# A change to a kernel

A Trainium2 kernel in raw Bass. Each change is traced through the code before it is run; then its result is given, and at the end why.

## The inputs

From the reference program:

~~~python
kernel_name = 'mk_conv_seq_d4_conv_nhwc256_r2_38a86e'
~~~

The reference program's inputs, by name, type and shape:

~~~text
x: float32 [64, 32, 32, 128]
L0_conv_w1: float32 [256, 256]
L0_conv_b1: float32 [256]
L0_conv_w2: float32 [256]
L0_conv_b2: float32 []
L0_conv_w_y: float32 [128]
L1_conv_Wq: float32 [128, 16]
L1_conv_bq: float32 [16]
L1_conv_Wk: float32 [128, 16]
L1_conv_bk: float32 [16]
L1_conv_Wv: float32 [128, 128]
L1_conv_bv: float32 [128]
L1_conv_gamma: float32 []
L2_conv_wq: float32 [128, 16]
L2_conv_bq: float32 [16]
L2_conv_wk: float32 [128, 16]
L2_conv_bk: float32 [16]
L2_conv_wv: float32 [128, 128]
L2_conv_bv: float32 [128]
L3_conv_w1: float32 [256, 256]
L3_conv_b1: float32 [256]
L3_conv_w2: float32 [256]
L3_conv_b2: float32 []
L3_conv_w_y: float32 [128]
~~~

## The kernel

This version passes the check below.

~~~python
from contextlib import ExitStack
import numpy as np
import concourse.bass as bass
from concourse import mybir
F32 = mybir.dt.float32
F32R = mybir.dt.float32r
ALU = mybir.AluOpType
ACT = mybir.ActivationFunctionType
AX_X = mybir.AxisListType.X
P = 128
SIDE = 32
CELLS = SIDE * SIDE
BATCH = 64
HID = 256
DQK = 16
BANK = 512
def spiral_path():
    cy = cx = SIDE // 2
    path, seen = [], set()
    def visit(ring, y, x):
        if 0 <= y < SIDE and 0 <= x < SIDE and (y, x) not in seen:
            seen.add((y, x))
            path.append((ring, y, x))
    visit(0, cy, cx)
    for r in range(1, SIDE // 2 + 1):
        top, bottom, left, right = cy - r, cy + r, cx - r, cx + r
        for x in range(left, right + 1):
            visit(r, top, x)
        for y in range(top + 1, bottom + 1):
            visit(r, y, right)
        for x in range(right - 1, left - 1, -1):
            visit(r, bottom, x)
        for y in range(bottom - 1, top, -1):
            visit(r, y, left)
    return path
LATE, OLD, NEW, STEP = range(4)
def neighbours(y, x):
    near = ((y - 1, x), (y + 1, x), (y, x - 1), (y, x + 1))
    return [(a, b) for a, b in near if 0 <= a < SIDE and 0 <= b < SIDE]
def wavefront():
    path = spiral_path()
    rank = {(y, x): n for n, (_, y, x) in enumerate(path)}
    level, ring = {}, {}
    for n, (r, y, x) in enumerate(path):
        earlier = [level[c] for c in neighbours(y, x) if rank[c] < n]
        level[y, x] = max(earlier, default=-1 if (y, x) != (0, 0) else 0) + 1
        ring[y, x] = r
    order = sorted(level, key=lambda c: (level[c], ring[c]))
    at = {c: n for n, c in enumerate(order)}
    starts = [0]
    for n, c in enumerate(order):
        if level[c] == len(starts):
            starts.append(n)
    starts.append(CELLS)
    sums_late, sums_old, sums_new, steps, edges, last_read = [], [], [], [], [], [0] * CELLS
    for lv in range(len(starts) - 1):
        late_ops, old_ops, new_ops, step_ops, edge_runs = [], [], [], [], []
        def run(ops, key, n, a, b):
            if ops and ops[-1][0] == key:
                _, n0, k, a0, b0 = ops[-1]
                follows = all((s is None) == (s0 is None) and (s is None or s == s0 + k)
                              for s, s0 in ((a, a0), (b, b0)))
                if n == n0 + k and follows:
                    ops[-1] = (key, n0, k + 1, a0, b0)
                    return
            ops.append((key, n, 1, a, b))
        by_turn = {}
        ops = {LATE: late_ops, OLD: old_ops, NEW: new_ops}
        for n in range(starts[lv], starts[lv + 1]):
            c = order[n]
            near = neighbours(*c)
            late = sorted((at[d] for d in near if rank[d] > rank[c]), reverse=True)
            early = sorted(at[d] for d in near if rank[d] < rank[c])
            before = [a for a in early if rank[order[a]] == rank[c] - 1]
            early = [a for a in early if a not in before]
            assert all(level[order[a]] < lv for a in early + before)
            assert all(level[order[a]] > lv for a in late)
            for a in early + before:
                last_read[a] = max(last_read[a], lv)
            old = [a for a in early if level[order[a]] < lv - 1]
            new = [a for a in early if level[order[a]] == lv - 1] + before
            terms = ([(a, LATE, t) for t, a in enumerate(late)] + [(a, OLD, t) for t, a in enumerate(old)]
                     + [(a, NEW, t) for t, a in enumerate(new, 4 - len(new))])
            (a, kind, _), (b, kind_b, t) = terms[:2]
            assert kind != NEW
            by_turn.setdefault((kind_b, t), []).append((n, a, b))
            for a, kind, t in terms[2:]:
                by_turn.setdefault((kind, t), []).append((n, None, a))
            if len(near) < 4:
                run(edge_runs, len(near), n, None, None)
            for t, a in enumerate(new, 4 - len(new)):
                by_turn.setdefault((STEP, t), []).append((n, 4 / len(near), a))
        for (kind, turn), terms in sorted(by_turn.items()):
            for n, a, b in terms:
                if kind == STEP:
                    run(step_ops, (turn, a), n, None, b)
                else:
                    run(ops[kind], turn, n, a, b)
        sums_late.append([o[1:] for o in late_ops])
        sums_old.append([o[1:] for o in old_ops])
        sums_new.append([o[1:] for o in new_ops])
        steps.append([(n, k, b, factor) for (_, factor), n, k, _, b in step_ops])
        edges.append([(n, k, count) for count, n, k, _, _ in edge_runs])
    grid = np.array([y * SIDE + x for y, x in order])
    return grid, starts, sums_late, sums_old, sums_new, steps, edges, last_read
GRID, STARTS, SUMS_LATE, SUMS_OLD, SUMS_NEW, STEPS, EDGES, LAST_READ = wavefront()
LEVELS = len(STARTS) - 1
def chunk_levels():
    first = [0, 2]
    for lv in range(2, LEVELS):
        if STARTS[lv + 1] - STARTS[first[-1]] > CELLS // 8 and lv > first[-1]:
            first.append(lv)
    return first + [LEVELS]
CHUNKS = chunk_levels()
def positive(engine, semaphore, value):
    if not isinstance(value, int) or value > 0:
        engine.wait_ge(semaphore, value)
def scan_layer(nc, sems, tag, psum, src, dst, w1, b1, w2, b2, w_y):
    IMAGES = 32
    ROUNDS = BATCH // IMAGES
    HALVES = HID // P
    WIDE = max(b - a for a, b in zip(STARTS, STARTS[1:]))
    assert WIDE * IMAGES <= BANK
    NC = len(CHUNKS) - 1
    with ExitStack() as ctx:
        sb = lambda name, shape, dt=F32: ctx.enter_context(nc.sbuf_tensor(f"{tag}_{name}", shape, dt))
        sem = lambda name: sems.enter_context(nc.semaphore(f"{tag}_{name}"))
        x = sb("x", [P, IMAGES, CELLS])
        near = [sb(f"near{k}", [P, IMAGES, WIDE]) for k in range(2)]
        hidden = [sb(f"hidden{h}", [P, IMAGES, WIDE]) for h in range(HALVES)]
        w1_own = sb("w1_own", [P, HID])
        w1_near = sb("w1_near", [P, HID])
        w1_sum = sb("w1_sum", [P, HID])
        b1_col = sb("b1_col", [P, HALVES])
        w2_col = sb("w2_col", [P, HALVES])
        wy_rows = sb("wy_rows", [P, P])
        wy_col = sb("wy_col", [P, 1])
        b2_col = sb("b2_col", [P, 1])
        b2wy = sb("b2wy", [P, 1])
        w2wy = [sb(f"w2wy{h}", [P, P]) for h in range(HALVES)]
        pre = [[psum[k][:, h * BANK:(h + 1) * BANK] for h in range(HALVES)] for k in range(2)]
        step = [psum[2][:, k * BANK:(k + 1) * BANK] for k in range(2)]
        weights_in = sem("weights_in")
        weights_ready = sem("weights_ready")
        loaded = [sem(f"loaded{k}") for k in range(NC)]
        stored = [sem(f"stored{k}") for k in range(NC)]
        late_ready = sem("late_ready")
        near_turn = sem("near_turn")
        pre_ready = sem("pre_ready")
        tanh_ready = sem("tanh_ready")
        step_ready = sem("step_ready")
        updated = sem("updated")
        block = ctx.enter_context(nc.Block())
        def images(r):
            return slice(r * IMAGES, (r + 1) * IMAGES)
        def chunk(k):
            return slice(STARTS[CHUNKS[k]], STARTS[CHUNKS[k + 1]])
        def cells(t, lv):
            return t[:, :, 0:STARTS[lv + 1] - STARTS[lv]]
        def columns(t, lv, a=None, k=None):
            n = STARTS[lv + 1] - STARTS[lv]
            a, k = (0, n) if a is None else (a - STARTS[lv], k)
            return t[:, 0:IMAGES * n].rearrange("p (b n) -> p b n", b=IMAGES)[:, :, a:a + k]
        def late_count(lv):
            return sum(len(SUMS_LATE[v]) for v in range(lv))
        def turn_count(lv):
            return sum(len(kind[v]) for kind in (SUMS_OLD, SUMS_NEW, EDGES, STEPS) for v in range(lv))
        LATE_ROUND, TURN_ROUND = late_count(LEVELS), turn_count(LEVELS)
        assert turn_count(1) == 0
        def load(sp, r, k):
            sp.dma_start(x[:, :, chunk(k)], src[images(r), :, chunk(k)].rearrange("b c n -> c b n")
                         ).then_inc(loaded[k], 16)
        def reload(sp, r, k):
            sp.wait_ge(stored[k], 16 * (r + 1))
            sp.wait_ge(updated, r * LEVELS + max(max(LAST_READ[chunk(k)]) + 1, CHUNKS[k + 1]))
            load(sp, r + 1, k)
        @block.sync
        def _(sp):
            with nc.allow_non_contiguous_dma(reason="small weight columns"):
                for dram, tile in ((w1[0:P, :], w1_own[:]), (w1[P:2 * P, :], w1_near[:]),
                                   (b1.rearrange("(h p) -> p h", p=P), b1_col[:]),
                                   (w2.rearrange("(h p) -> p h", p=P), w2_col[:]),
                                   (w_y.rearrange("(a c) -> a c", a=1).to_broadcast([P, P]), wy_rows[:]),
                                   (w_y.rearrange("(c a) -> c a", a=1), wy_col[:]),
                                   (b2.to_broadcast([P, 1]), b2_col[:])):
                    sp.dma_start(tile, dram).then_inc(weights_in, 16)
                for k in range(NC):
                    load(sp, 0, k)
                for r in range(ROUNDS):
                    for k in range(NC):
                        sp.wait_ge(updated, r * LEVELS + CHUNKS[k + 1])
                        sp.dma_start(dst[images(r), :, chunk(k)].rearrange("b c n -> c b n"),
                                     x[:, :, chunk(k)]).then_inc(stored[k], 16)
                        if r + 1 < ROUNDS and k >= 2:
                            reload(sp, r, k - 1)
                    if r + 1 < ROUNDS:
                        reload(sp, r, NC - 1)
                        reload(sp, r, 0)
                for k in range(NC):
                    sp.wait_ge(stored[k], 16 * ROUNDS)
        @block.gpsimd
        def _(pool):
            with pool.Fori(0, ROUNDS) as r:
                for k in range(NC):
                    pool.wait_ge(loaded[k], 16 * (r + 1))
                for lv in range(LEVELS):
                    if lv >= 2:
                        pool.wait_ge(pre_ready, (r * LEVELS + lv - 1) * HALVES)
                    for n, (a, k, s0, s1) in enumerate(SUMS_LATE[lv]):
                        out = near[lv % 2][:, :, a - STARTS[lv]:a - STARTS[lv] + k]
                        if s0 is None:
                            pool.wait_ge(late_ready, r * LATE_ROUND + late_count(lv) + n)
                        in0 = out if s0 is None else x[:, :, s0:s0 + k]
                        nc.gpsimd.tensor_tensor(out, in0, x[:, :, s1:s1 + k], ALU.add).then_inc(late_ready, 1)
        @block.vector
        def _(dve):
            dve.wait_ge(weights_in, 16 * 7)
            nc.vector.tensor_scalar(w1_sum[:], w1_near[:], 0.25, None, ALU.mult).then_inc(weights_ready, 1)
            nc.vector.tensor_tensor(b2wy[:], b2_col[:], wy_col[:], ALU.mult).then_inc(weights_ready, 1)
            for h in range(HALVES):
                nc.vector.tensor_scalar(w2wy[h][:], wy_rows[:], w2_col[:, h:h + 1], None,
                                        ALU.mult).then_inc(weights_ready, 1)
            dve.wait_ge(weights_ready, 2 + HALVES)
            def sum_before_step(lv, r):
                dve.wait_ge(late_ready, r * LATE_ROUND + late_count(lv + 1))
                turn = r * TURN_ROUND + turn_count(lv)
                if SUMS_OLD[lv]:
                    dve.wait_ge(updated, r * LEVELS + lv - 1)
                n = 0
                for op in (*SUMS_OLD[lv], *SUMS_NEW[lv]):
                    a, k, s0, s1 = op
                    out = near[lv % 2][:, :, a - STARTS[lv]:a - STARTS[lv] + k]
                    if s0 is None and n > 0:
                        dve.wait_ge(near_turn, turn + n)
                    in0 = out if s0 is None else x[:, :, s0:s0 + k]
                    if n < len(SUMS_OLD[lv]):
                        nc.vector.tensor_tensor(out, in0, x[:, :, s1:s1 + k], ALU.add).then_inc(near_turn, 1)
                    else:
                        nc.vector.scalar_tensor_tensor(out, x[:, :, s1:s1 + k], b2wy[:], in0,
                                                       ALU.add, ALU.add).then_inc(near_turn, 1)
                    n += 1
                for a, k, count in EDGES[lv]:
                    out = near[lv % 2][:, :, a - STARTS[lv]:a - STARTS[lv] + k]
                    if n > 0:
                        dve.wait_ge(near_turn, turn + n)
                    nc.vector.tensor_scalar(out, out, 4.0 / count, None, ALU.mult).then_inc(near_turn, 1)
                    n += 1
                return turn, n
            def add_steps(lv, turn, n):
                dve.wait_ge(near_turn, turn + n)
                written = set()
                for a, k, s1, factor in STEPS[lv]:
                    if written & set(range(a, a + k)):
                        dve.wait_ge(near_turn, turn + n)
                    written |= set(range(a, a + k))
                    out = near[lv % 2][:, :, a - STARTS[lv]:a - STARTS[lv] + k]
                    nc.vector.scalar_tensor_tensor(out, columns(step[(lv - 1) % 2], lv - 1, s1, k), factor, out,
                                                   ALU.mult, ALU.add).then_inc(near_turn, 1)
                    n += 1
            with dve.Fori(0, ROUNDS) as r:
                for lv in range(LEVELS):
                    if lv + 1 < LEVELS:
                        done = sum_before_step(lv + 1, r)
                    dve.wait_ge(step_ready, r * LEVELS + lv + 1)
                    if lv + 1 < LEVELS:
                        add_steps(lv + 1, *done)
                    own = x[:, :, STARTS[lv]:STARTS[lv + 1]]
                    nc.vector.scalar_tensor_tensor(own, columns(step[lv % 2], lv), b2wy[:], own,
                                                   ALU.add, ALU.add).then_inc(updated, 1)
        @block.scalar
        def _(act):
            act.wait_ge(weights_in, 16 * 7)
            with act.Fori(0, ROUNDS) as r:
                for lv in range(LEVELS):
                    for h in range(HALVES):
                        act.wait_ge(pre_ready, (r * LEVELS + lv) * HALVES + h + 1)
                        nc.scalar.activation(cells(hidden[h], lv), columns(pre[lv % 2][h], lv),
                                             ACT.Tanh, bias=b1_col[:, h:h + 1]).then_inc(tanh_ready, 1)
        @block.tensor
        def _(pe):
            pe.wait_ge(weights_ready, 2 + HALVES)
            def own_products(lv):
                for h in range(HALVES):
                    nc.tensor.matmul(columns(pre[lv % 2][h], lv), w1_own[:, h * P:(h + 1) * P],
                                     x[:, :, STARTS[lv]:STARTS[lv + 1]], start=True, stop=False)
            with pe.Fori(0, ROUNDS) as r:
                for k in range(NC):
                    pe.wait_ge(loaded[k], 16 * (r + 1))
                own_products(0)
                for lv in range(LEVELS):
                    if lv == 0:
                        pe.wait_ge(late_ready, r * LATE_ROUND + late_count(1))
                    else:
                        pe.wait_ge(near_turn, r * TURN_ROUND + turn_count(lv + 1))
                    for h in range(HALVES):
                        nc.tensor.matmul(columns(pre[lv % 2][h], lv), w1_sum[:, h * P:(h + 1) * P],
                                         cells(near[lv % 2], lv), start=False, stop=True).then_inc(pre_ready, 1)
                    for h in range(HALVES):
                        pe.wait_ge(tanh_ready, (r * LEVELS + lv) * HALVES + h + 1)
                        mm = nc.tensor.matmul(columns(step[lv % 2], lv), w2wy[h][:], cells(hidden[h], lv),
                                              start=(h == 0), stop=(h == HALVES - 1))
                    mm.then_inc(step_ready, 1)
                    if lv + 1 < LEVELS:
                        own_products(lv + 1)
def attention_layer(nc, sems, tag, psum, src, dst, wq, bq, wk, bk, wv, bv, gamma):
    MT = CELLS // P
    HALVES = CELLS // BANK
    DEEP = 4
    PROBS = 4
    LOW_ROW, HIGH_ROW = 80, 96
    with ExitStack() as ctx:
        sb = lambda name, shape, dt=F32: ctx.enter_context(nc.sbuf_tensor(f"{tag}_{name}", shape, dt))
        sem = lambda name: sems.enter_context(nc.semaphore(f"{tag}_{name}"))
        x = [sb(f"x{u}", [P, CELLS]) for u in range(DEEP)]
        q = [sb(f"q{u}", [P, CELLS], F32R) for u in range(DEEP)]
        k = [sb(f"k{u}", [P, CELLS], F32R) for u in range(DEEP)]
        v = [sb(f"v{u}", [P, MT, P]) for u in range(DEEP)]
        probs = [sb(f"probs{n}", [P, CELLS]) for n in range(PROBS)]
        psum_keys = [sb(f"prob_sum{u}", [P, CELLS]) for u in range(2)]
        mixed = [sb(f"mixed{u}", [P, CELLS]) for u in range(2)]
        scaled = sb("scaled", [P, CELLS])
        out = [sb(f"out{u}", [P, CELLS]) for u in range(2)]
        top = [sb(f"top{u}", [P, MT]) for u in range(2)]
        minus_top = [sb(f"minus_top{u}", [P, MT, P], F32R) for u in range(2)]
        share = sb("share", [P, MT])
        wq_rows = sb("wq_rows", [P, P])
        wk_rows = sb("wk_rows", [P, P])
        wv_sb = sb("wv_sb", [P, P])
        bq_rows = sb("bq_rows", [P, 1])
        bk_rows = sb("bk_rows", [P, 1])
        bv_col = sb("bv_col", [P, 1])
        gamma_col = sb("gamma_col", [P, 1])
        ident = sb("ident", [P, P])
        ident_r = sb("ident_r", [P, P], F32R)
        ones = sb("ones", [P, 1])
        rows_ps, keys_ps, mix_ps, misc_ps = psum
        weights_in, consts_ready, ident_turn = sem("weights_in"), sem("consts_ready"), sem("ident_turn")
        x_in = [sem(f"x_in{u}") for u in range(DEEP)]
        out_stored = [sem(f"out_stored{u}") for u in range(2)]
        k_proj, q_proj, v_proj = sem("k_proj"), sem("q_proj"), sem("v_proj")
        k_high, q_high, v_ready = sem("k_high"), sem("q_high"), sem("v_ready")
        k_low, q_low = sem("k_low"), sem("q_low")
        rows_ready, row_max = sem("rows_ready"), sem("row_max")
        top_high, top_low, top_rows, top_added = (sem(n) for n in ("top_high", "top_low", "top_rows", "top_added"))
        keys_ready, probs_ready = sem("keys_ready"), sem("probs_ready")
        probs_mixed, probs_summed = sem("probs_mixed"), sem("probs_summed")
        mix_copied = sem("mix_copied")
        sum_cols, share_ready, share_rows = sem("sum_cols"), sem("share_ready"), sem("share_rows")
        share_turn, scaled_ready, out_ready = sem("share_turn"), sem("scaled_ready"), sem("out_ready")
        block = ctx.enter_context(nc.Block())
        WEIGHTS = 14 + (gamma is not None)
        CONSTS = 6 + (gamma is None) + 2
        def steps(part):
            def exists(i, u):
                return lambda d: not isinstance(i, int) or 0 <= DEEP * i + u + d < BATCH
            for u in (-2, -1, *range(DEEP)):
                part(0, u, exists(0, u))
            return exists
        def pipeline(engine, part):
            exists = steps(part)
            with engine.Fori(1, BATCH // DEEP - 1) as i:
                for u in range(DEEP):
                    part(i, u, exists(i, u))
            last = BATCH // DEEP - 1
            for u in range(DEEP + 1):
                part(last, u, exists(last, u))
        @block.sync
        def _(sp):
            sp.wait_ge(consts_ready, CONSTS)
            with nc.allow_non_contiguous_dma(reason="small weight columns"):
                for g in range(3):
                    rows = slice(32 * g, 32 * g + DQK)
                    sp.dma_start(wq_rows[:, rows], wq).then_inc(weights_in, 16)
                    sp.dma_start(wk_rows[:, rows], wk).then_inc(weights_in, 16)
                for g in range(3):
                    rows = slice(32 * g, 32 * g + DQK)
                    sp.dma_start(bq_rows[rows, :], bq.rearrange("(d a) -> d a", a=1)).then_inc(weights_in, 16)
                    sp.dma_start(bk_rows[rows, :], bk.rearrange("(d a) -> d a", a=1)).then_inc(weights_in, 16)
                sp.dma_start(wv_sb[:], wv).then_inc(weights_in, 16)
                sp.dma_start(bv_col[:], bv.rearrange("(c a) -> c a", a=1)).then_inc(weights_in, 16)
                if gamma is not None:
                    sp.dma_start(gamma_col[:], gamma.to_broadcast([P, 1])).then_inc(weights_in, 16)
            def part(i, u, job):
                j = DEEP * i + u
                if job(3):
                    positive(sp, out_ready, j)
                    sp.dma_start(x[(u + 3) % DEEP][:], src[bass.ds(j + 3, 1), :, :].rearrange("b c n -> c (b n)")
                                 ).then_inc(x_in[(u + 3) % DEEP], 16)
                if job(-1):
                    sp.wait_ge(out_ready, j)
                    sp.dma_start(dst[bass.ds(j - 1, 1), :, :].rearrange("b c n -> c (b n)"),
                                 out[(u - 1) % 2][:]).then_inc(out_stored[(u - 1) % 2], 16)
            sp.dma_start(x[0][:], src[0, :, :]).then_inc(x_in[0], 16)
            pipeline(sp, part)
            for u in range(2):
                sp.wait_ge(out_stored[u], 16 * BATCH // 2)
        @block.gpsimd
        def _(pool):
            nc.gpsimd.memset(wq_rows[:], 0.0).then_inc(consts_ready, 1)
            nc.gpsimd.memset(wk_rows[:], 0.0).then_inc(consts_ready, 1)
            nc.gpsimd.memset(bq_rows[:], 0.0).then_inc(consts_ready, 1)
            nc.gpsimd.memset(bk_rows[:], 0.0).then_inc(ident_turn, 1)
            nc.gpsimd.memset(ones[:], 1.0).then_inc(consts_ready, 1)
            nc.gpsimd.memset(ident[:], 0.0).then_inc(ident_turn, 1)
            pool.wait_ge(ident_turn, 2)
            nc.gpsimd.affine_select(out=bk_rows[:], in_=bk_rows[:], compare_op=ALU.not_equal, fill=1.0,
                                    base=-LOW_ROW, pattern=[[0, 1]], channel_multiplier=1).then_inc(ident_turn, 1)
            nc.gpsimd.affine_select(out=ident[:], in_=ident[:], compare_op=ALU.not_equal, fill=1.0,
                                    base=0, pattern=[[-1, P]], channel_multiplier=1).then_inc(consts_ready, 1)
            pool.wait_ge(ident_turn, 3)
            nc.gpsimd.affine_select(out=bk_rows[:], in_=bk_rows[:], compare_op=ALU.not_equal, fill=1.0,
                                    base=-HIGH_ROW, pattern=[[0, 1]], channel_multiplier=1).then_inc(consts_ready, 1)
            if gamma is None:
                nc.gpsimd.memset(gamma_col[:], 1.0).then_inc(consts_ready, 1)
            def part(i, u, job):
                if not job(0):
                    return
                j = DEEP * i + u
                total = psum_keys[u % 2]
                positive(pool, sum_cols, j - 1)
                for t in range(1, MT):
                    pool.wait_ge(probs_ready, (MT * j + t + 1) * HALVES)
                    if t > 1:
                        pool.wait_ge(probs_summed, (MT - 1) * j + t - 1)
                    in0 = probs[0][:] if t == 1 else total[:]
                    nc.gpsimd.tensor_tensor(total[:], in0, probs[t % PROBS][:], ALU.add
                                            ).then_inc(probs_summed, 1)
            pipeline(pool, part)
        @block.vector
        def _(dve):
            for u in range(2):
                nc.vector.memset(minus_top[u][:].bitcast(F32), 0.0).then_inc(consts_ready, 1)
            dve.wait_ge(consts_ready, CONSTS)
            nc.vector.tensor_copy(ident_r[:], ident[:]).then_inc(ident_turn, 1)
            dve.wait_ge(weights_in, 16 * WEIGHTS)
            nc.vector.tensor_tensor(bv_col[:], bv_col[:], gamma_col[:], ALU.mult).then_inc(ident_turn, 1)
            dve.wait_ge(ident_turn, 5)
            def part(i, u, job):
                j = DEEP * i + u
                nxt, new, old = (u + 1) % DEEP, (u + 2) % DEEP, (u - 1) % DEEP
                def row_maximum(t):
                    if job(1):
                        dve.wait_ge(rows_ready, MT * (j + 1) + t + 1)
                        nc.vector.reduce_max(top[nxt % 2][:, t:t + 1], rows_ps[:], AX_X).then_inc(row_max, 1)
                row_maximum(0)
                if job(-1):
                    dve.wait_ge(sum_cols, j)
                    positive(dve, share_rows, j - 1)
                    nc.vector.reciprocal(share[:], misc_ps[:, 0:MT]).then_inc(share_turn, 1)
                    dve.wait_ge(share_turn, j)
                    nc.vector.tensor_scalar(share[:], share[:], gamma_col[:], None, ALU.mult).then_inc(share_ready, 1)
                    dve.wait_ge(share_rows, j)
                    dve.wait_ge(mix_copied, j)
                    positive(dve, out_ready, j - 1)
                    nc.vector.tensor_tensor(scaled[:], misc_ps[:], mixed[old % 2][:], ALU.mult).then_inc(scaled_ready, 1)
                row_maximum(1)
                if job(-1):
                    dve.wait_ge(scaled_ready, j)
                    stores = 16 * ((DEEP // 2) * i + (u - 1) // 2)
                    positive(dve, out_stored[old % 2], stores)
                    nc.vector.scalar_tensor_tensor(out[old % 2][:], scaled[:], bv_col[:], x[old][:],
                                                   ALU.add, ALU.add).then_inc(out_ready, 1)
                if job(2):
                    dve.wait_ge(k_high, j + 3)
                    rows = slice(32, 64)
                    nc.vector.scalar_tensor_tensor(k[new][rows, :], misc_ps[rows, :], bk_rows[rows, :], k[new][rows, :],
                                                   ALU.add, ALU.subtract).then_inc(k_low, 1)
                row_maximum(2)
                if job(2):
                    dve.wait_ge(q_high, j + 3)
                    rows = slice(64, 96)
                    nc.vector.scalar_tensor_tensor(q[new][rows, :], misc_ps[rows, :], bq_rows[rows, :], q[new][rows, :],
                                                   ALU.add, ALU.subtract).then_inc(q_low, 1)
                for t in range(3, MT):
                    row_maximum(t)
                if job(1):
                    tops, minus = top[nxt % 2], minus_top[nxt % 2]
                    dve.wait_ge(row_max, MT * (j + 2))
                    positive(dve, top_rows, j)
                    nc.vector.tensor_scalar(minus[:, :, HIGH_ROW], tops[:], -1.0, None, ALU.mult).then_inc(top_high, 1)
                    dve.wait_ge(top_high, j + 2)
                    nc.vector.scalar_tensor_tensor(minus[:, :, LOW_ROW], tops[:], -1.0, minus[:, :, HIGH_ROW],
                                                   ALU.mult, ALU.subtract).then_inc(top_low, 1)
                    dve.wait_ge(top_rows, j + 2)
                    rows = slice(64, P)
                    nc.vector.tensor_tensor(q[nxt][rows, :], misc_ps[rows, :], q[nxt][rows, :],
                                            ALU.add).then_inc(top_added, 1)
            pipeline(dve, part)
        @block.scalar
        def _(act):
            act.wait_ge(weights_in, 16 * WEIGHTS)
            act.wait_ge(ident_turn, 5)
            def part(i, u, job):
                j = DEEP * i + u
                new = (u + 2) % DEEP
                def exponentials(t):
                    if not job(0):
                        return
                    tile = probs[t % PROBS]
                    for h in range(HALVES):
                        act.wait_ge(keys_ready, (MT * j + t) * HALVES + h + 1)
                        if h == 0:
                            positive(act, probs_mixed, MT * j + t - PROBS + 1)
                            if t >= PROBS:
                                before = (MT - 1) * j + (t - PROBS if t > PROBS else 1)
                            else:
                                before = (MT - 1) * (j - 1) + MT - PROBS + t
                            positive(act, probs_summed, before)
                        half = slice(h * BANK, (h + 1) * BANK)
                        nc.scalar.activation(tile[:, half], keys_ps[:, half], ACT.Exp).then_inc(probs_ready, 1)
                if job(-1):
                    act.wait_ge(probs_mixed, MT * j)
                    positive(act, scaled_ready, j - 2)
                    nc.scalar.activation(mixed[(u - 1) % 2][:], mix_ps[:], ACT.Copy).then_inc(mix_copied, 1)
                exponentials(0)
                exponentials(1)
                if job(2):
                    act.wait_ge(k_proj, j + 3)
                    nc.scalar.activation(k[new][:], misc_ps[:], ACT.Identity, bias=bk_rows[:]).then_inc(k_high, 1)
                exponentials(2)
                if job(2):
                    act.wait_ge(q_proj, j + 3)
                    nc.scalar.activation(q[new][:], misc_ps[:], ACT.Identity, bias=bq_rows[:]).then_inc(q_high, 1)
                exponentials(3)
                if job(2):
                    act.wait_ge(v_proj, j + 3)
                    nc.scalar.activation(v[new][:].rearrange("p t c -> p (t c)"), misc_ps[:],
                                         ACT.Copy).then_inc(v_ready, 1)
                for t in range(4, MT):
                    exponentials(t)
            pipeline(act, part)
        @block.tensor
        def _(pe):
            pe.wait_ge(weights_in, 16 * WEIGHTS)
            pe.wait_ge(ident_turn, 5)
            def part(i, u, job):
                j = DEEP * i + u
                cur, nxt, new, old = u % DEEP, (u + 1) % DEEP, (u + 2) % DEEP, (u - 1) % DEEP
                def key_energies(t):
                    if not job(0):
                        return
                    if t == 0:
                        pe.wait_ge(top_added, j + 1)
                    for h in range(HALVES):
                        half = slice(h * BANK, (h + 1) * BANK)
                        positive(pe, probs_ready, (MT * j + t - 1) * HALVES + h + 1)
                        nc.tensor.matmul(keys_ps[:, half], k[cur][:, t * P:(t + 1) * P], q[cur][:, half],
                                         start=True, stop=True).then_inc(keys_ready, 1)
                def row_energies(t):
                    if not job(1):
                        return
                    if t == 0:
                        pe.wait_ge(k_low, j + 2)
                        pe.wait_ge(q_low, j + 2)
                    positive(pe, row_max, MT * (j + 1) + t)
                    for h in range(HALVES):
                        half = slice(h * BANK, (h + 1) * BANK)
                        mm = nc.tensor.matmul(rows_ps[:, half], q[nxt][:, t * P:(t + 1) * P], k[nxt][:, half],
                                              start=True, stop=True)
                    mm.then_inc(rows_ready, 1)
                def mix(t, h):
                    if not job(0):
                        return
                    if t == 0 and h == 0:
                        pe.wait_ge(v_ready, j + 1)
                        positive(pe, mix_copied, j)
                    half = slice(h * BANK, (h + 1) * BANK)
                    pe.wait_ge(probs_ready, (MT * j + t) * HALVES + h + 1)
                    mm = nc.tensor.matmul(mix_ps[:, half], v[cur][:, t, :], probs[t % PROBS][:, half],
                                          start=(t == 0), stop=(t == MT - 1))
                    if h == HALVES - 1:
                        mm.then_inc(probs_mixed, 1)
                def project(weights, done):
                    for h in range(HALVES):
                        half = slice(h * BANK, (h + 1) * BANK)
                        mm = nc.tensor.matmul(misc_ps[:, half], weights[:], x[new][:, half], start=True, stop=True)
                    mm.then_inc(done, 1)
                key_energies(0)
                row_energies(0)
                if job(-1):
                    pe.wait_ge(probs_summed, (MT - 1) * j)
                    if job(0):
                        pe.wait_ge(top_added, j + 1)
                    positive(pe, scaled_ready, j - 1)
                    for t in range(MT):
                        mm = nc.tensor.matmul(misc_ps[:, t:t + 1], psum_keys[old % 2][:, t * P:(t + 1) * P], ones[:],
                                              start=True, stop=True)
                    mm.then_inc(sum_cols, 1)
                key_energies(1)
                if job(-1):
                    pe.wait_ge(share_ready, j)
                    for t in range(MT):
                        mm = nc.tensor.matmul(misc_ps[:, t * P:(t + 1) * P], share[:, t:t + 1].to_broadcast([P, P]),
                                              ident[:], start=True, stop=True)
                    mm.then_inc(share_rows, 1)
                row_energies(1)
                mix(0, 0)
                mix(0, 1)
                key_energies(2)
                if job(2):
                    pe.wait_ge(x_in[new], 16 * i + 16 * ((u + 2) // DEEP + 1))
                    positive(pe, v_ready, j + 2)
                    positive(pe, scaled_ready, j)
                    positive(pe, top_added, j + 1)
                    project(wk_rows, k_proj)
                row_energies(2)
                mix(1, 0)
                mix(1, 1)
                key_energies(3)
                if job(2):
                    pe.wait_ge(k_low, j + 3)
                    project(wq_rows, q_proj)
                row_energies(3)
                mix(2, 0)
                mix(2, 1)
                key_energies(4)
                if job(2):
                    pe.wait_ge(q_low, j + 3)
                    for t in range(MT):
                        mm = nc.tensor.matmul(misc_ps[:, t * P:(t + 1) * P], x[new][:, t * P:(t + 1) * P], wv_sb[:],
                                              start=True, stop=True)
                    mm.then_inc(v_proj, 1)
                row_energies(4)
                mix(3, 0)
                mix(3, 1)
                for t in range(5, MT):
                    key_energies(t)
                    row_energies(t)
                    mix(t - 1, 0)
                    mix(t - 1, 1)
                mix(MT - 1, 0)
                if job(1):
                    pe.wait_ge(top_low, j + 2)
                    pe.wait_ge(v_ready, j + 3) if job(2) else None
                    for t in range(MT):
                        mm = nc.tensor.matmul(misc_ps[:, t * P:(t + 1) * P], minus_top[nxt % 2][:, t, :], ident_r[:],
                                              start=True, stop=True)
                    mm.then_inc(top_rows, 1)
                mix(MT - 1, 1)
            pipeline(pe, part)
def build(nc, t):
    with ExitStack() as ctx:
        psum = [ctx.enter_context(nc.psum_tensor(f"psum{n}", [P, CELLS], F32)) for n in range(4)]
        layers(nc, ctx, psum, t)
def layers(nc, sems, psum, t):
    inner = [nc.dram_tensor(f"layer{n}_out", [BATCH, P, CELLS], F32, kind="Internal").ap() for n in range(3)]
    scan_layer(nc, sems, "L0", psum, t["x_cells"], inner[0], *(t[f"L0_conv_{n}"] for n in ("w1", "b1", "w2", "b2", "w_y")))
    attention_layer(nc, sems, "L1", psum, inner[0], inner[1],
                    *(t[f"L1_conv_{n}"] for n in ("Wq", "bq", "Wk", "bk", "Wv", "bv", "gamma")))
    attention_layer(nc, sems, "L2", psum, inner[1], inner[2],
                    *(t[f"L2_conv_{n}"] for n in ("wq", "bq", "wk", "bk", "wv", "bv")), None)
    scan_layer(nc, sems, "L3", psum, inner[2], t["y_cells"], *(t[f"L3_conv_{n}"] for n in ("w1", "b1", "w2", "b2", "w_y")))
def kernel(**inputs):
    import concourse.bacc as bacc
    from concourse.bass_utils import run_bass_kernel_spmd
    arrays = {n: np.asarray(a) for n, a in inputs.items()}
    x = arrays.pop("x").reshape(BATCH, CELLS, P)[:, GRID, :]
    arrays["x_cells"] = np.ascontiguousarray(x.transpose(0, 2, 1))
    for n in ("L0_conv_b2", "L3_conv_b2", "L1_conv_gamma"):
        arrays[n] = arrays[n].reshape(1, 1)
    nc = bacc.Bacc("TRN2", target_bir_lowering=False, num_devices=1)
    t = {n: nc.dram_tensor(n, a.shape, F32, kind="ExternalInput").ap() for n, a in arrays.items()}
    t["y_cells"] = nc.dram_tensor("y_cells", [BATCH, P, CELLS], F32, kind="ExternalOutput").ap()
    build(nc, t)
    got = run_bass_kernel_spmd(nc, [arrays], core_ids=[0]).results[0]["y_cells"]
    y = np.empty((BATCH, CELLS, P), np.float32)
    y[:, GRID, :] = got.transpose(0, 2, 1)
    return y.reshape(BATCH, SIDE, SIDE, P)
~~~

## The check

Each version is built for the chip and then run in the instruction-level simulator with its race detector on. The run must end, and the outputs must be finite and agree with the reference within bounds. A version can fail by a data race, a semaphore race, a deadlock, NaN or inf, wrong values, a read of memory that it has not written, or a refusal by the build. The simulator fills memory that was never written with NaN and refuses most reads of bytes that still belong to an earlier tile.

## Change 1, to the kernel above

~~~diff
--- before.py
+++ after.py
@@ -307,6 +307,7 @@
     HALVES = CELLS // BANK
     DEEP = 4
     PROBS = 4
+    SHARES = MT - 4
     LOW_ROW, HIGH_ROW = 80, 96
     with ExitStack() as ctx:
         sb = lambda name, shape, dt=F32: ctx.enter_context(nc.sbuf_tensor(f"{tag}_{name}", shape, dt))
@@ -322,7 +323,7 @@
         out = [sb(f"out{u}", [P, CELLS]) for u in range(2)]
         top = [sb(f"top{u}", [P, MT]) for u in range(2)]
         minus_top = [sb(f"minus_top{u}", [P, MT, P], F32R) for u in range(2)]
-        share = sb("share", [P, MT])
+        share = sb("share", [P, CELLS])
         wq_rows = sb("wq_rows", [P, P])
         wk_rows = sb("wk_rows", [P, P])
         wv_sb = sb("wv_sb", [P, P])
@@ -332,7 +333,7 @@
         gamma_col = sb("gamma_col", [P, 1])
         ident = sb("ident", [P, P])
         ident_r = sb("ident_r", [P, P], F32R)
-        ones = sb("ones", [P, 1])
+        ones = sb("ones", [P, P])
         rows_ps, keys_ps, mix_ps, misc_ps = psum
         weights_in, consts_ready, ident_turn = sem("weights_in"), sem("consts_ready"), sem("ident_turn")
         x_in = [sem(f"x_in{u}") for u in range(DEEP)]
@@ -345,8 +346,8 @@
         keys_ready, probs_ready = sem("keys_ready"), sem("probs_ready")
         probs_mixed, probs_summed = sem("probs_mixed"), sem("probs_summed")
         mix_copied = sem("mix_copied")
-        sum_cols, share_ready, share_rows = sem("sum_cols"), sem("share_ready"), sem("share_rows")
-        share_turn, scaled_ready, out_ready = sem("share_turn"), sem("scaled_ready"), sem("out_ready")
+        sum_rows, share_ready = sem("sum_rows"), sem("share_ready")
+        scaled_ready, out_ready = sem("scaled_ready"), sem("out_ready")
         block = ctx.enter_context(nc.Block())
         WEIGHTS = 14 + (gamma is not None)
         CONSTS = 6 + (gamma is None) + 2
@@ -417,7 +418,7 @@
                     return
                 j = DEEP * i + u
                 total = psum_keys[u % 2]
-                positive(pool, sum_cols, j - 1)
+                positive(pool, sum_rows, j - 1)
                 for t in range(1, MT):
                     pool.wait_ge(probs_ready, (MT * j + t + 1) * HALVES)
                     if t > 1:
@@ -434,7 +435,8 @@
             nc.vector.tensor_copy(ident_r[:], ident[:]).then_inc(ident_turn, 1)
             dve.wait_ge(weights_in, 16 * WEIGHTS)
             nc.vector.tensor_tensor(bv_col[:], bv_col[:], gamma_col[:], ALU.mult).then_inc(ident_turn, 1)
-            dve.wait_ge(ident_turn, 5)
+            nc.vector.tensor_scalar(wv_sb[:], wv_sb[:], gamma_col[:], None, ALU.mult).then_inc(ident_turn, 1)
+            dve.wait_ge(ident_turn, 6)
             def part(i, u, job):
                 j = DEEP * i + u
                 nxt, new, old = (u + 1) % DEEP, (u + 2) % DEEP, (u - 1) % DEEP
@@ -442,37 +444,40 @@
                     if job(1):
                         dve.wait_ge(rows_ready, MT * (j + 1) + t + 1)
                         nc.vector.reduce_max(top[nxt % 2][:, t:t + 1], rows_ps[:], AX_X).then_inc(row_max, 1)
-                row_maximum(0)
+                part_of = CELLS // SHARES
+                for t in range(SHARES):
+                    row_maximum(t)
+                    if job(-1):
+                        if t == 0:
+                            dve.wait_ge(sum_rows, j)
+                            positive(dve, scaled_ready, j - 1)
+                        cols = slice(t * part_of, (t + 1) * part_of)
+                        nc.vector.reciprocal(share[:, cols], misc_ps[:, cols]).then_inc(share_ready, 1)
+                row_maximum(MT - 4)
+                if job(2):
+                    dve.wait_ge(k_high, j + 3)
+                    rows = slice(32, 64)
+                    nc.vector.scalar_tensor_tensor(k[new][rows, :], misc_ps[rows, :], bk_rows[rows, :], k[new][rows, :],
+                                                   ALU.add, ALU.subtract).then_inc(k_low, 1)
+                row_maximum(MT - 3)
+                if job(2):
+                    dve.wait_ge(q_high, j + 3)
+                    rows = slice(64, 96)
+                    nc.vector.scalar_tensor_tensor(q[new][rows, :], misc_ps[rows, :], bq_rows[rows, :], q[new][rows, :],
+                                                   ALU.add, ALU.subtract).then_inc(q_low, 1)
                 if job(-1):
-                    dve.wait_ge(sum_cols, j)
-                    positive(dve, share_rows, j - 1)
-                    nc.vector.reciprocal(share[:], misc_ps[:, 0:MT]).then_inc(share_turn, 1)
-                    dve.wait_ge(share_turn, j)
-                    nc.vector.tensor_scalar(share[:], share[:], gamma_col[:], None, ALU.mult).then_inc(share_ready, 1)
-                    dve.wait_ge(share_rows, j)
+                    dve.wait_ge(share_ready, SHARES * j)
                     dve.wait_ge(mix_copied, j)
                     positive(dve, out_ready, j - 1)
-                    nc.vector.tensor_tensor(scaled[:], misc_ps[:], mixed[old % 2][:], ALU.mult).then_inc(scaled_ready, 1)
-                row_maximum(1)
+                    nc.vector.tensor_tensor(scaled[:], share[:], mixed[old % 2][:], ALU.mult).then_inc(scaled_ready, 1)
+                row_maximum(MT - 2)
                 if job(-1):
                     dve.wait_ge(scaled_ready, j)
                     stores = 16 * ((DEEP // 2) * i + (u - 1) // 2)
                     positive(dve, out_stored[old % 2], stores)
                     nc.vector.scalar_tensor_tensor(out[old % 2][:], scaled[:], bv_col[:], x[old][:],
                                                    ALU.add, ALU.add).then_inc(out_ready, 1)
-                if job(2):
-                    dve.wait_ge(k_high, j + 3)
-                    rows = slice(32, 64)
-                    nc.vector.scalar_tensor_tensor(k[new][rows, :], misc_ps[rows, :], bk_rows[rows, :], k[new][rows, :],
-                                                   ALU.add, ALU.subtract).then_inc(k_low, 1)
-                row_maximum(2)
-                if job(2):
-                    dve.wait_ge(q_high, j + 3)
-                    rows = slice(64, 96)
-                    nc.vector.scalar_tensor_tensor(q[new][rows, :], misc_ps[rows, :], bq_rows[rows, :], q[new][rows, :],
-                                                   ALU.add, ALU.subtract).then_inc(q_low, 1)
-                for t in range(3, MT):
-                    row_maximum(t)
+                row_maximum(MT - 1)
                 if job(1):
                     tops, minus = top[nxt % 2], minus_top[nxt % 2]
                     dve.wait_ge(row_max, MT * (j + 2))
@@ -489,7 +494,7 @@
         @block.scalar
         def _(act):
             act.wait_ge(weights_in, 16 * WEIGHTS)
-            act.wait_ge(ident_turn, 5)
+            act.wait_ge(ident_turn, 6)
             def part(i, u, job):
                 j = DEEP * i + u
                 new = (u + 2) % DEEP
@@ -512,27 +517,26 @@
                     act.wait_ge(probs_mixed, MT * j)
                     positive(act, scaled_ready, j - 2)
                     nc.scalar.activation(mixed[(u - 1) % 2][:], mix_ps[:], ACT.Copy).then_inc(mix_copied, 1)
-                exponentials(0)
-                exponentials(1)
+                for t in range(MT - 3):
+                    exponentials(t)
                 if job(2):
                     act.wait_ge(k_proj, j + 3)
                     nc.scalar.activation(k[new][:], misc_ps[:], ACT.Identity, bias=bk_rows[:]).then_inc(k_high, 1)
-                exponentials(2)
+                exponentials(MT - 3)
                 if job(2):
                     act.wait_ge(q_proj, j + 3)
                     nc.scalar.activation(q[new][:], misc_ps[:], ACT.Identity, bias=bq_rows[:]).then_inc(q_high, 1)
-                exponentials(3)
+                exponentials(MT - 2)
                 if job(2):
                     act.wait_ge(v_proj, j + 3)
                     nc.scalar.activation(v[new][:].rearrange("p t c -> p (t c)"), misc_ps[:],
                                          ACT.Copy).then_inc(v_ready, 1)
-                for t in range(4, MT):
-                    exponentials(t)
+                exponentials(MT - 1)
             pipeline(act, part)
         @block.tensor
         def _(pe):
             pe.wait_ge(weights_in, 16 * WEIGHTS)
-            pe.wait_ge(ident_turn, 5)
+            pe.wait_ge(ident_turn, 6)
             def part(i, u, job):
                 j = DEEP * i + u
                 cur, nxt, new, old = u % DEEP, (u + 1) % DEEP, (u + 2) % DEEP, (u - 1) % DEEP
@@ -575,59 +579,47 @@
                         half = slice(h * BANK, (h + 1) * BANK)
                         mm = nc.tensor.matmul(misc_ps[:, half], weights[:], x[new][:, half], start=True, stop=True)
                     mm.then_inc(done, 1)
-                key_energies(0)
-                row_energies(0)
-                if job(-1):
+                def sum_probabilities():
+                    if not job(-1):
+                        return
                     pe.wait_ge(probs_summed, (MT - 1) * j)
                     if job(0):
                         pe.wait_ge(top_added, j + 1)
-                    positive(pe, scaled_ready, j - 1)
-                    for t in range(MT):
-                        mm = nc.tensor.matmul(misc_ps[:, t:t + 1], psum_keys[old % 2][:, t * P:(t + 1) * P], ones[:],
+                    else:
+                        pe.wait_ge(share_ready, SHARES * (j - 1))
+                    for h in range(HALVES):
+                        half = slice(h * BANK, (h + 1) * BANK)
+                        mm = nc.tensor.matmul(misc_ps[:, half], ones[:], psum_keys[old % 2][:, half],
                                               start=True, stop=True)
-                    mm.then_inc(sum_cols, 1)
-                key_energies(1)
-                if job(-1):
-                    pe.wait_ge(share_ready, j)
-                    for t in range(MT):
-                        mm = nc.tensor.matmul(misc_ps[:, t * P:(t + 1) * P], share[:, t:t + 1].to_broadcast([P, P]),
-                                              ident[:], start=True, stop=True)
-                    mm.then_inc(share_rows, 1)
-                row_energies(1)
-                mix(0, 0)
-                mix(0, 1)
-                key_energies(2)
-                if job(2):
-                    pe.wait_ge(x_in[new], 16 * i + 16 * ((u + 2) // DEEP + 1))
-                    positive(pe, v_ready, j + 2)
-                    positive(pe, scaled_ready, j)
-                    positive(pe, top_added, j + 1)
-                    project(wk_rows, k_proj)
-                row_energies(2)
-                mix(1, 0)
-                mix(1, 1)
-                key_energies(3)
-                if job(2):
-                    pe.wait_ge(k_low, j + 3)
-                    project(wq_rows, q_proj)
-                row_energies(3)
-                mix(2, 0)
-                mix(2, 1)
-                key_energies(4)
-                if job(2):
-                    pe.wait_ge(q_low, j + 3)
-                    for t in range(MT):
-                        mm = nc.tensor.matmul(misc_ps[:, t * P:(t + 1) * P], x[new][:, t * P:(t + 1) * P], wv_sb[:],
-                                              start=True, stop=True)
-                    mm.then_inc(v_proj, 1)
-                row_energies(4)
-                mix(3, 0)
-                mix(3, 1)
-                for t in range(5, MT):
+                    mm.then_inc(sum_rows, 1)
+                def project_k():
+                    if job(2):
+                        pe.wait_ge(x_in[new], 16 * i + 16 * ((u + 2) // DEEP + 1))
+                        positive(pe, v_ready, j + 2)
+                        positive(pe, share_ready, SHARES * j)
+                        positive(pe, top_added, j + 1)
+                        project(wk_rows, k_proj)
+                def project_q():
+                    if job(2):
+                        pe.wait_ge(k_low, j + 3)
+                        project(wq_rows, q_proj)
+                def project_v():
+                    if job(2):
+                        pe.wait_ge(q_low, j + 3)
+                        for t in range(MT):
+                            mm = nc.tensor.matmul(misc_ps[:, t * P:(t + 1) * P], x[new][:, t * P:(t + 1) * P],
+                                                  wv_sb[:], start=True, stop=True)
+                        mm.then_inc(v_proj, 1)
+                beside = {1: sum_probabilities, MT - 4: project_k, MT - 3: project_q, MT - 2: project_v}
+                key_energies(0)
+                row_energies(0)
+                for t in range(1, MT):
                     key_energies(t)
-                    row_energies(t)
+                    if t in beside:
+                        beside[t]()
                     mix(t - 1, 0)
                     mix(t - 1, 1)
+                    row_energies(t)
                 mix(MT - 1, 0)
                 if job(1):
                     pe.wait_ge(top_low, j + 2)
~~~

### Trace

1. The hunks, in order.
 - `SHARES = MT - 4`: with MT = 8 this is 4.
 - `share` grows from [P, 8] to [P, 1024]; `ones` grows from [P, 1] to [P, P].
 - Semaphores: `sum_cols`, `share_rows` and `share_turn` go; `sum_rows` arrives; `share_ready` now counts 4 per image.
 - Pool: the reuse wait of `psum_keys` names `sum_rows`.
 - Vector setup: `wv_sb` is scaled by `gamma_col`; `ident_turn` reaches 6 and its readers wait for 6.
 - Vector part: four reciprocals interleave with row maxima 0..3; the k and q fixes follow maxima 4 and 5; `scaled` reads `share`; `out` follows maximum 6.
 - Scalar: the k, q, v copies move behind exponentials 4, 5, 6.
 - Tensor: `ones` times `psum_keys` fills both halves of `misc_ps` at t = 1; projections sit at t = 4, 5, 6; `row_energies(t)` moves behind `mix(t-1)`.

2. Arithmetic. `keys_ps` holds key by query, so `psum_keys` is [key within tile, query]. `nc.tensor.matmul(misc_ps[:, half], ones[:], psum_keys[old % 2][:, half], ...)` gives out[c, n] = sum over p of `psum_keys`[p, n], repeated on every partition c. Its reciprocal is the former `share_rows` without gamma. Gamma now enters through `wv_sb`, hence `v` and `mix_ps`; `bv_col` was already scaled. The result is still gamma·(mix/sum + bv) + x. In L2 `gamma_col` is memset to 1.0 before `consts_ready`, so the formula holds there too.

3. Operands and initialization. Each new sum matmul has a 128×128 fp32 stationary operand, 512 moving columns and one 2 KiB output bank, within the one-bank limit in the Trainium skill's PSUM page. The reciprocal slices are 256 columns: 0–255, 256–511, 512–767, 768–1023, so none crosses a bank. VectorE may read PSUM and write SBUF, with one PSUM input here. `ones[:]` is fully memset by `nc.gpsimd.memset(ones[:], 1.0)`, which counts in `consts_ready`. All of `share` is written by the four slices before `scaled` reads it. SBUF growth is about 4.5 KiB a partition; the large tiles (x, q, k, v, probs at 16 KiB each, the rest about 40 KiB) stay far below the limit.

4. Setup counts. Pool gives `ident_turn` 1, 2 and 3. Could Vector's increments satisfy Pool's waits for 2 or 3? Vector first does `dve.wait_ge(consts_ready, CONSTS)`, which includes the last `bk_rows` select, issued after the wait for 3. Vector then gives 4, 5, 6. `wv_sb` is scaled after all weight DMAs by `dve.wait_ge(weights_in, 16 * WEIGHTS)`, and Tensor waits for 6 before reading it. The suspicion closes.

5. Who owns `misc_ps` in a steady part j = 10? Its order is sum, k, q, v, top.
 - The sum waits `top_added` 11, so the last reader of the preceding top result is finished.
 - `project_k` waits `share_ready` 40, all ten sums' four reads, with `v_ready` 12 and `top_added` 11.
 - `project_q` waits `k_low` 13; Vector made that after `k_high` 13, so the Scalar read is covered too.
 - `project_v` waits `q_low` 13, likewise behind `q_high`.
 - The top matmuls wait `top_low` 12 and `v_ready` 13.
 Scalar and Vector reads of this memory are separated: k and q fixes wait for Scalar's copies, and Vector reads top only after `top_rows`, which follows `v_ready`. No same-bank overlap remains.

6. Is 40 the right level for `share_ready`? Parts 1..10 give 4 each; the loop's parts 1..3 are in the prologue and start at j = 1. In part 0 the threshold is 0 and `positive` drops the wait. Parts -2 and -1 give negative integers and drop it as well. All increments come from Vector, in its FIFO order, so 40 cannot be met by a later image's partial count.

7. The end. Part 61 is the last with `job(2)`. In part 62 only the sum and top use `misc_ps`, with no `project_k` wait between them. Does top overwrite the sum while a reciprocal reads it? Vector executes `dve.wait_ge(share_ready, SHARES * j)` before `scaled`, and `top_low` comes later on the same engine; Tensor waits for `top_low` 64. The chain is explicit. Part 63 has `job(0)`, so its sum waits `top_added` 64, exactly what part 62 makes. Part 64 takes the `else`: `share_ready` 4·63 = 252, all reads of part 63's sum. Its reciprocals reach 256 and `scaled` waits for 256.

8. Deadlock through the moved sum, part j. Vector does row maximum 0, then waits `sum_rows` j. Tensor reaches the sum after `key_energies(1)`, needing exponential 0, which needs only earlier mixing and earlier Pool sums. `probs_summed` 7j needs all exponentials of image j-1, already behind Tensor's `mix(MT - 1, 1)` of that part. Pool's `sum_rows` wait for j-2 was met by then. Tensor then does mix 0 and row 1; row 1 waits maximum 0, which Vector did before waiting on the sum. No loop.

9. Deadlock around `project_k`. It needs reciprocal 3, behind maximum 3, behind `row_energies(3)`, issued at t = 3 before t = 4. Scalar reaches the k copy after exponential 4; `key_energies(4)` is before `project_k`, and that exponential needs `probs_mixed` 8j+1, from mix 0. Vector needs maximum 4 before `k_low`; `row_energies(4)` follows `project_k` and needs only maximum 3. Then `project_q` gets `k_low`.

10. Around q and v. At t = 5, key 5 needs exponential 4, before the k copy. Vector's q fix needs maximum 5; row 5 follows `project_q`, not `q_low`. At t = 6, key 6 needs exponential 5, before Scalar's q wait; `project_v` needs `q_low`. Row 6 follows it, and Vector's `scaled` in between needs only `mix_copied` j, made at Scalar's part start. Scalar's v copy needs `v_proj`, with exponential 6 before it served by key 6. Key 7 and mix 7 then proceed; top waits for maximum 7 and v. No cycle appears.

11. Reuse elsewhere. `share` is rewritten only after `positive(dve, scaled_ready, j - 1)`; slices 1..3 follow slice 0's wait. `scaled` waits `out_ready` j-1, and `out` waits `scaled_ready` j. `psum_keys` is overwritten for image j only after `sum_rows` j-1, the sum of image j-2 in the same slot. `mixed` waits `scaled_ready` j-2, its reader two images back. The x slot reload still waits `out_ready` j.

12. First trips. In part -2 only the projections run, at t = 4, 5, 6; Vector and Scalar skip maxima and exponentials and expect counts 1, 1, 1. In part -1, `project_k` waits `v_ready` 1; rows need `k_low` 1 and `q_low` 1. Part 0 has no sum, and `project_k` waits `top_added` 1. All are produced by the same part or by earlier parts.

13. Forecast. No fault was found in values, counts or order. The riskiest access is the split reciprocal's prolonged read of `misc_ps` before the K projection overwrites it; `positive(pe, share_ready, SHARES * j)` closes it, and at the end Vector's own `share_ready` wait ahead of `top_low` does. The version is expected to pass.

Verdict before the run: it passes the check (chance of passing: 92 in 100).

### Result

The version passed the check.

## Why change 1 passed

A near version deadlocked:

~~~text
DeadlockException: Deadlock detected!
simulate(): machine quiescent with 63 timeline(s) still parked — deadlock:
  core 0 I-10058: parked on SemWait { wait: SyncWait { sync_type: semaphore, id: 138, ant_name: Some("L1_q_proj"), wait_mode: sem_ge_imm, wait_value: Some(2), wait_reg: None }, receive_overhead_ns: 8 }
  core 0 I-11134: parked on SemWait { wait: SyncWait { sync_type: semaphore, id: 143, ant_name: Some("L1_k_low"), wait_mode: sem_ge_imm, wait_value: Some(2), wait_reg: None }, receive_overhead_ns: 29 }
[cut]
~~~

From that version to this one (the hunks that bear on the fault; 2 others are left out):

~~~diff
--- before.py
+++ after.py
@@ -454,5 +454,16 @@
                         cols = slice(t * part_of, (t + 1) * part_of)
                         nc.vector.reciprocal(share[:, cols], misc_ps[:, cols]).then_inc(share_ready, 1)
-                row_maximum(SHARES)
+                row_maximum(MT - 4)
+                if job(2):
+                    dve.wait_ge(k_high, j + 3)
+                    rows = slice(32, 64)
+                    nc.vector.scalar_tensor_tensor(k[new][rows, :], misc_ps[rows, :], bk_rows[rows, :], k[new][rows, :],
+                                                   ALU.add, ALU.subtract).then_inc(k_low, 1)
+                row_maximum(MT - 3)
+                if job(2):
+                    dve.wait_ge(q_high, j + 3)
+                    rows = slice(64, 96)
+                    nc.vector.scalar_tensor_tensor(q[new][rows, :], misc_ps[rows, :], bq_rows[rows, :], q[new][rows, :],
+                                                   ALU.add, ALU.subtract).then_inc(q_low, 1)
                 if job(-1):
                     dve.wait_ge(share_ready, SHARES * j)
@@ -465,18 +478,5 @@
                     nc.vector.scalar_tensor_tensor(out[old % 2][:], scaled[:], bv_col[:], x[old][:],
                                                    ALU.add, ALU.add).then_inc(out_ready, 1)
-                row_maximum(SHARES + 1)
-                if job(2):
-                    dve.wait_ge(k_high, j + 3)
-                    rows = slice(32, 64)
-                    nc.vector.scalar_tensor_tensor(k[new][rows, :], misc_ps[rows, :], bk_rows[rows, :], k[new][rows, :],
-                                                   ALU.add, ALU.subtract).then_inc(k_low, 1)
-                row_maximum(SHARES + 2)
-                if job(2):
-                    dve.wait_ge(q_high, j + 3)
-                    rows = slice(64, 96)
-                    nc.vector.scalar_tensor_tensor(q[new][rows, :], misc_ps[rows, :], bq_rows[rows, :], q[new][rows, :],
-                                                   ALU.add, ALU.subtract).then_inc(q_low, 1)
-                for t in range(SHARES + 3, MT):
-                    row_maximum(t)
+                row_maximum(MT - 1)
                 if job(1):
                     tops, minus = top[nxt % 2], minus_top[nxt % 2]
~~~

The easiest place to break was the order of the row maxima and the K and Q fixes on Vector. At each projecting t, Tensor issues `key_energies(t)`, then `beside[t]()`, the two mixes and last `row_energies(t)`. At t = 5, `project_q` waits `k_low`, so row 5 cannot be computed until the K fix is done. The passing Vector code puts that fix after `row_maximum(MT - 4)`, which is maximum 4, and row 4 comes before `project_q`. Likewise the Q fix follows maximum 5, and row 5 comes before `project_v`, which waits `q_low`.

The near version put the K fix after `row_maximum(SHARES + 1)`, maximum 5. Row 5 stood behind `project_q`, `project_q` behind `k_low`, and `k_low` behind maximum 5: a cycle. Its Q fix after maximum 6 had the same shape with `project_v`.

The message fits part -1, the first with `job(1)`: `k_low` ≥ j + 3 = 2 is likely Tensor's `project_q`, and `q_proj` ≥ 2 likely Scalar's Q copy behind it. Part -2 escapes because its row maxima are skipped. The rule comes from the code: in-order queues with a wait whose producer stands behind the waiter.

The trace in hindsight. The forecast was right. Steps 9 and 10 decided it, with "`row_energies(4)` follows `project_k` and needs only maximum 3" and row 5 following "`project_q`, not `q_low`". The near run's deadlock confirms that this placement is what matters.
Step 8 is false in saying exponential 0 "needs only earlier mixing and earlier Pool sums": it also waits `keys_ready`, and the Scalar copy before it waits `scaled_ready` j - 2.
Step 10 is false in saying `scaled` "needs only `mix_copied` j": it also waits `share_ready` 4j and `out_ready` j - 1, both made earlier on Vector. Neither adds a cycle. The pass settles the remaining order and value doubts in the simulator; no chip run is shown.

To carry over. When work is moved along two in-order engines, check for each wait that its producer does not stand behind an instruction that needs something issued after the waiter; here, the K fix must follow only maxima whose rows precede `project_q`.
